# A change to a kernel

A Trainium2 kernel in raw Bass. Each change is traced through the code before it is run; then its result is given, and at the end why.

## The inputs

From the reference program:

~~~python
kernel_name = 'mk_flamingo_gated_d1_seqx_r4_5e4576'
~~~

The reference program's inputs, by name, type and shape:

~~~text
x: float32 [8, 512, 512]
ctx_2048: float32 [8, 1601, 512]
_lenS2: int32 [8]
g_xattn: float32 [1]
g_ffn: float32 [1]
L0_xattn_w_q: float32 [512, 512]
L0_xattn_b_q: float32 [512]
L0_xattn_w_k: float32 [512, 512]
L0_xattn_b_k: float32 [512]
L0_xattn_w_v: float32 [512, 512]
L0_xattn_b_v: float32 [512]
L0_xattn_w_k_img: float32 [512, 512]
L0_xattn_b_k_img: float32 [512]
L0_xattn_w_v_img: float32 [512, 512]
L0_xattn_b_v_img: float32 [512]
L0_xattn_w_o: float32 [512, 512]
L0_xattn_b_o: float32 [512]
L0_xattn_g_q: float32 [512]
L0_xattn_g_k: float32 [512]
L0_xattn_g_k_img: float32 [512]
L0_ffn_W1: float32 [2048, 512]
L0_ffn_b1: float32 [2048]
L0_ffn_W2: float32 [512, 2048]
L0_ffn_b2: float32 [512]
~~~

## The kernel

This version passes the check below. Parts that the changes do not touch are left out, as marked.

~~~python
from contextlib import ExitStack
import concourse.bass as bass
from concourse import mybir
ALU = mybir.AluOpType
ACT = mybir.ActivationFunctionType
AX = mybir.AxisListType
F32 = mybir.dt.float32
F32R = mybir.dt.float32r
BF16 = mybir.dt.bfloat16
I32 = mybir.dt.int32
RMAX = bass.bass_isa.ReduceOp.max
RADD = bass.bass_isa.ReduceOp.add
P = 128
B, SQ, D = 8, 512, 512
SK, NIMG = 1601, 257
NTXT = SK - NIMG
HD = 32
HG = P // HD
NG = D // P
# ... lines 20 to 24 left out
QT = SQ // P
SCALE = HD ** -0.5
# ... lines 27 to 31 left out
AUX = 5
class Names:
# ... lines 34 to 37 left out
    def banks(self, name, n):
        return self.ctx.enter_context(self.nc.psum_tensor(f"{self.prefix}_{name}", [P, n, 512], F32))
    def sem(self, name):
        return self.ctx.enter_context(self.nc.semaphore(f"{self.prefix}_{name}"))
def split_matmuls(nc, out, stat_hi, stat_lo, move_hi, move_lo, chunks):
    last = None
    for c in range(chunks):
        pairs = ((stat_hi, move_hi), (stat_hi, move_lo), (stat_lo, move_hi))
        for j, (s, m) in enumerate(pairs):
            last = nc.tensor.matmul(out, s(c), m(c), start=(c == 0 and j == 0),
                                    stop=(c == chunks - 1 and j == 2))
    return last
def repeat(nc, eng, start, end):
    return nc.Fori(start, end, engines=bass.OrderedEngineSet([eng.engine]), hint_back_edge=True)
def prepare_weights(nc, ident, sources, parts, tag):
    with ExitStack() as ctx:
        a = Names(nc, ctx, tag)
        nat = [a.sb(f"nat{w}", [P, NG, D]) for w in range(len(sources))]
        ps = a.banks("ps", 8)
# ... lines 57 to 71 left out
        def _(pe):
            pe.wait_ge(ident_set, 2)
            for n, (w, c) in enumerate(jobs):
# ... lines 75 to 78 left out
                for o in range(NG):
                    last = pe.transpose(ps[:, n % 8, o * P:(o + 1) * P], nat[w][:, o, c * P:(c + 1) * P], ident[:])
                last.then_inc(turned, 1)
# ... lines 82 to 95 left out
class Tile:
    def __init__(self, segs, s, i, k):
# ... lines 98 to 103 left out
        self.half = (base + k) // 2 + i * (seg.T // 2)
        self.next_half = (base + k + 1) // 2 + i * (seg.T // 2)
        before = 0
# ... lines 107 to 111 left out
        self.first = isinstance(self.n, int) and self.n == 0
        self.last = isinstance(self.n, int) and self.n == sum(x.n * x.T for x in segs) - 1
# ... lines 114 to 132 left out
def rstd_steps(dve, eng_col, ss, step, scale, eps, sq_done, sq_value, base, extra):
    V, R0, T1, T2, R = range(5)
    col = lambda c: eng_col[:, c:c + 1]
    dve.tensor_scalar(col(V), ss, scale, eps, ALU.mult, ALU.add).then_inc(step, 1)
    dve.wait_ge(sq_done, sq_value)
    dve.reciprocal(col(R0), col(5)).then_inc(step, 1)
    dve.wait_ge(step, base + 2)
    dve.scalar_tensor_tensor(col(T1), col(R0), col(R0), col(V), ALU.mult, ALU.mult).then_inc(step, 1)
    dve.wait_ge(step, base + 3)
    dve.tensor_scalar(col(T2), col(T1), -0.5, 1.5, ALU.mult, ALU.add).then_inc(step, 1)
    dve.wait_ge(step, base + 4)
    dve.scalar_tensor_tensor(col(R), col(T2), col(R0), extra, ALU.mult, ALU.mult).then_inc(step, 1)
    dve.wait_ge(step, base + 5)
    return col(R)
# ... lines 147 to 151 left out
class Token:
# ... lines 153 to 178 left out
    def at(self, step):
        return Token(self.i, self.k + step)
# ... lines 181 to 190 left out
def project(nc, ident, x, ctx_in, lens, weights, rows, scratch):
    kh_d, kl_d, v_d, qh_d, ql_d, aux_d = scratch
    TXT_FULL = 10
    REM = NTXT - TXT_FULL * P
# ... lines 195 to 198 left out
    with ExitStack() as ctx:
# ... lines 200 to 204 left out
        kn = [a.sb(f"kn{p}", [P, D]) for p in range(2)]
# ... lines 206 to 226 left out
        psx, psk, psv, pst = (a.banks(n, 2) for n in ("psx", "psk", "psv", "pst"))
# ... lines 228 to 233 left out
        S = {n: a.sem(n) for n in names}
# ... lines 235 to 237 left out
        def norm_of(t):
            u = t.at(AHEAD)
            return u if u.real and u.kind == "q" else None
        @block.sync
        def _(sp):
            def load(t):
# ... lines 244 to 248 left out
                elif kind == "txt":
                    k0 = NIMG + idx * P
                    sp.dma_start(xin[x4][:], ctx_in[i, k0:k0 + P, :]).then_inc(x_ready[x4], 16)
                elif kind == "q":
                    sp.dma_start(xin[x4][:], x[i, idx * P:(idx + 1) * P, :]).then_inc(x_landed[x4], 16)
                elif kind == "extra":
# ... lines 255 to 258 left out
            def store(t):
# ... lines 260 to 263 left out
                out_k = lambda dst, src, **how: sp.dma_start(dst, src, **how).then_inc(k_saved[p], 16)
                out_v = lambda dst, src: sp.dma_start(dst, src).then_inc(v_saved[t.vp], 16)
# ... lines 266 to 274 left out
                elif kind == "rem":
                    for r in range(2):
                        at = slice(r * REM, (r + 1) * REM)
                        out_k(khv[2 * idx + r, :, :, NTXT - REM:NTXT].bitcast(F32), h3[:, :, at])
                        out_k(klv[2 * idx + r, :, :, NTXT - REM:NTXT].bitcast(F32), l3[:, :, at])
                        out_v(vv[2 * idx + r, NTXT - REM:NTXT, :, :], v3[at])
                else:
                    k0 = idx * P + (NTXT if kind == "img" else 0)
                    out_k(khv[i, :, :, k0:k0 + P].bitcast(F32), h3)
                    out_k(klv[i, :, :, k0:k0 + P].bitcast(F32), l3)
                    out_v(vv[i, k0:k0 + P, :, :], v3)
            def step(t):
                u = t.at(AHEAD)
                if u.real:
                    load(u)
                if not early(t.n, 1):
                    store(t.at(-1))
# ... lines 292 to 324 left out
        def _(pe):
            def turn(dst, src, done):
                for c in range(NG):
                    last = pe.transpose(dst[:, c * P:(c + 1) * P], src[:, c * P:(c + 1) * P], ident[:])
                last.then_inc(done, 1)
# ... lines 330 to 334 left out
            def turn_k(t):
# ... lines 336 to 338 left out
                turn(pst[:, t.p, :], kn[t.p], S["tk_done"])
            def products(out, p, weight, chunks):
                hi, lo = weight
                for c in chunks:
                    s = slice(c * P, (c + 1) * P)
                    for j, (stay, move) in enumerate(((xh, hi), (xh, lo), (xl, hi))):
                        last = pe.matmul(out, stay[p][:, s], move[:, c, :], start=(c == 0 and j == 0), stop=(c == NG - 1 and j == 2))
                return last
            def step(t):
# ... lines 348 to 350 left out
                u = t.at(1)
                if u.real:
                    turn_x(u)
                before = None if early(n, 1) else t.at(-1)
# ... lines 355 to 371 left out
        def _(act):
# ... lines 373 to 383 left out
            def step(t):
# ... lines 385 to 387 left out
                u = t.at(1)
                if u.real:
                    high_x(u)
                before = None if early(n, 1) else t.at(-1)
# ... lines 392 to 394 left out
                act.activation(cols[p][:, 5:6], cols[p][:, 6:7], ACT.Sqrt, scale=1.0 / D, bias=RMS_EPS).then_inc(S["sq_done"], 1)
# ... lines 396 to 403 left out
                if q:
                    norm_sqrt(QT * q.i + q.idx, q.idx % 2)
                if not u.real:
                    finish_k(t)
            tokens(nc, act, step)
        @block.vector
        def _(dve):
            def norm_x(t):
                nq, p = QT * t.i + t.idx, t.idx % 2
                L, src = lcols[p], xin[t.x4]
                dve.wait_ge(x_landed[t.x4], 16 * (t.i + 1))
                r = layer_norm_rstd(dve, L, stats[p], src, S["ln_step"], 7 * nq, S["lnsq_done"], nq + 1)
                dve.tensor_scalar(src[:], src[:], L[:, 6:7], r, ALU.subtract, ALU.mult).then_inc(x_ready[t.x4], 16)
            def low_x(t):
                dve.wait_ge(S["xh_done"], t.n + 1)
                dve.tensor_tensor(xl[t.p][:], psx[:, t.p, :], xh[t.p][:].bitcast(F32), ALU.subtract).then_inc(S["xl_done"], 1)
            def low_k(t):
                p = t.p
                dve.wait_ge(S["kh_done"], t.n + 1)
                if not early(t.n, 2):
                    dve.wait_ge(k_saved[p], t.k_before)
                dve.tensor_tensor(kl[p][:], pst[:, p, :], kh[p][:].bitcast(F32), ALU.subtract).then_inc(S["kl_done"], 1)
            def step(t):
                p, n, kind = t.p, t.n, t.kind
                if early(n, 1):
                    low_x(t)
                u = t.at(1)
                if u.real:
                    low_x(u)
                before = None if early(n, 1) else t.at(-1)
                dve.wait_ge(S["mmk_done"], n + 1)
                dve.tensor_tensor(kb[p][:], psk[:, p, :], bias[group[kind]][:], ALU.add).then_inc(S["kb_done"], 1)
                dve.wait_ge(S["ss_done"], n + 1)
                live = one[:]
                if kind == "txt":
                    live = valid[:, bass.ds(t.i * TXT_FULL + t.idx, 1)]
                elif kind == "rem":
                    live = validr[:, t.idx:t.idx + 1]
                r = rstd_steps(dve, cols[p], cols[p][:, 6:7], S["step"], 1.0 / D, RMS_EPS, S["sq_done"], n + 1, 5 * n, live)
                if not early(n, 2):
                    dve.wait_ge(S["tk_done"], n - 1)
                dve.scalar_tensor_tensor(kn[p][:], kb[p][:], r, gain[group[kind]][:], ALU.mult, ALU.mult).then_inc(S["kn_done"], 1)
                if before:
                    low_k(before)
                q = norm_of(t)
                if q:
                    norm_x(q)
                if not u.real:
                    low_k(t)
            dve.wait_ge(S["const_in"], 16 * 8)
            dve.wait_ge(S["idx_set"], 5)
            dve.tensor_copy(len_f[:], len_i[:]).then_inc(S["len_set"], 1)
            dve.tensor_copy(idx_f[:], idx_i[:]).then_inc(S["len_set"], 1)
            dve.tensor_copy(kidx_f[:], kidx_i[:]).then_inc(S["len_set"], 1)
            dve.tensor_scalar(klen_f[:], klen_i[:], 0.0, None, ALU.max).then_inc(S["len_set"], 1)
            dve.wait_ge(S["len_set"], 4)
            for b in range(B):
                dve.tensor_scalar(valid[:, b * TXT_FULL:(b + 1) * TXT_FULL], idx_f[:, 0:TXT_FULL], len_f[:, b:b + 1], None,
                                  ALU.is_lt).then_inc(S["valid_set"], 1)
            for r in range(2):
                at = slice(r * REM, (r + 1) * REM)
                dve.tensor_tensor(validr[at, :], idx_f[at, TXT_FULL:].to_broadcast([REM, B // 2]),
                                  len_f[at, :].rearrange("p (j r) -> p r j", r=2)[:, r, :], ALU.is_lt).then_inc(S["valid_set"], 1)
            dve.wait_ge(S["valid_set"], B + 2)
            dve.tensor_scalar(aux[:, 0, 0:NTXT], kidx_f[:], klen_f[:], -MASKED, ALU.is_ge, ALU.mult).then_inc(S["aux_set"], 1)
            tokens(nc, dve, step)
class Group:
    def __init__(self, i, j):
        self.i, self.j = i, j
        self.G = 3 * i + j
        self.known = isinstance(i, int)
        self.first = self.known and self.G == 0
        self.last = self.known and self.G == GROUPS - 1
    def at(self, step):
        j = self.j + step
        return Group(self.i + (j // 3), j % 3)
    def below(self, n):
        return self.known and self.G < n
def attend(nc, scratch, out_t, b_v, b_v_img):
    kh_d, kl_d, v_d, qh_d, ql_d, aux_d = scratch
    ROWS = 3 * HD
    STACK = ROWS + AUX
    MROWS = ROWS + 1
# ... lines 487 to 493 stand in the diff
    IMG0 = 11
    LAST_PASS = [max(q for q in range(NPASS) if PASS[q][0] == t) for t in range(KT)]
    RING = 5
    SLOT = [0, 1, 2, 3, 4, 0, 1, 2, 0, 1, 2, 3, 4]
    TRIPLES = GROUPS // 3
    VT, ST, VI, SI = range(4)
    with ExitStack() as ctx:
        a = Names(nc, ctx, "at")
        kst = [a.sb(f"kst{p}", [STACK, HG, SK + 1], F32R) for p in range(3)]
        qst = [a.sb(f"qst{p}", [STACK, HG, SQ], F32R) for p in range(3)]
        vt = [a.sb(f"vt{p}", [P, KT, P]) for p in range(3)]
        probs = a.sb("probs", [P, RING, HG, SQ])
        ones = a.sb("ones", [P, HD])
        identb = a.sb("identb", [P, P], BF16)
        cm = a.sb("cm", [P, HG * QT, NCH - 1])
        top = a.sb("top", [P, HG * QT, 2])
        neg = a.sb("neg", [P, HG * QT, AUX], BF16)
        bv_in = a.sb("bv_in", [P, 2, NG])
        bv = a.sb("bv", [P, GROUPS])
        ev = a.sb("ev", [P, 4, SQ])
# ... lines 514 to 520 stand in the diff
        names = ("const_set bv_set st_done exp_done v_done s_done mx_full mx_free neg_step top_full top_copied "
                 "v_free s_free joined fin res_done saved const_dve").split()
        S = {n: a.sem(n) for n in names}
# ... lines 524 to 533 stand in the diff
            for j in range(3):
                body(Group(0, j))
            with repeat(nc, eng, 1, TRIPLES) as i:
                for j in range(3):
                    body(Group(i, j))
            for j in range(GROUPS - 3 * TRIPLES):
                body(Group(TRIPLES, j))
        @block.sync
        def _(sp):
            def load_stack(G):
                p, pair = G % 3, G // 2
                src_q = lambda d: d[G].bitcast(F32).rearrange("(h d) q -> d h q", d=HD)
                for r, d in enumerate((qh_d, ql_d, qh_d)):
                    sp.dma_start(qst[p][r * HD:(r + 1) * HD, :, :].bitcast(F32), src_q(d)).then_inc(q_in[p], 16)
                for h in range(HG):
                    for r, d in enumerate((kh_d, kh_d, kl_d)):
                        sp.dma_start(kst[p][r * HD:(r + 1) * HD, h, 0:SK].bitcast(F32),
                                     d[G, h * HD:(h + 1) * HD, :].bitcast(F32)).then_inc(k_in[p][h], 16)
                    sp.dma_start(kst[p][ROWS:STACK, h, 0:SK].bitcast(F32), aux_d[pair]).then_inc(k_in[p][h], 16)
            def load_values(G):
                p, full = G % 3, (KT - 1) * P
                sp.dma_start(vt[p][:, 0:KT - 1, :], v_d[G, 0:full, :].rearrange("(t k) d -> k t d", k=P)).then_inc(v_in[p], 16)
                sp.dma_start(vt[p][0:KLAST, KT - 1, :], v_d[G, full:SK, :]).then_inc(v_in[p], 16)
            def save(G):
                sp.wait_ge(S["res_done"], G + 1)
                sp.dma_start(out_t[G], res[:]).then_inc(S["saved"], 16)
            for r, src in enumerate((b_v, b_v_img)):
                sp.dma_start(bv_in[:, r, :], src.rearrange("(c p) -> p c", p=P), allow_slow_non_contiguous=True).then_inc(S["bv_set"], 16)
            sp.wait_ge(S["const_set"], NC)
            load_stack(0)
            load_values(0)
            load_stack(1)
            for G in range(GROUPS):
                if G + 2 < GROUPS:
                    if G:
                        sp.wait_ge(S["st_done"], NST * G)
                    load_stack(G + 2)
                if G + 1 < GROUPS:
                    if G >= 2:
                        sp.wait_ge(S["v_done"], NPASS * (G - 1))
                    load_values(G + 1)
                if G:
                    save(G - 1)
            save(GROUPS - 1)
            sp.wait_ge(S["saved"], 16 * GROUPS)
        @block.gpsimd
        def _(pool):
            pool.memset(ones[:], 1.0).then_inc(S["const_set"], 1)
            pool.memset(identb[:], 0.0).then_inc(S["const_set"], 1)
            pool.wait_ge(S["const_set"], 2)
            pool.affine_select(out=identb[:], in_=identb[:], compare_op=ALU.not_equal, fill=1.0, base=0,
                               pattern=[[-1, P]], channel_multiplier=1).then_inc(S["const_set"], 1)
            sets = [(kst[p][0:MROWS, :, SK:SK + 1], 0.0) for p in range(3)]
            sets += [(qst[p][ROWS:MROWS, :, :], 1.0) for p in range(3)]
            for n, (where, value) in enumerate(sets):
                pool.wait_ge(S["const_set"], 3 + n)
                pool.memset(where.bitcast(F32), value).then_inc(S["const_set"], 1)
            def join(G):
                pool.wait_ge(S["v_free"], 2 * G + 2)
                pool.wait_ge(S["s_free"], 2 * G + 2)
                if G:
                    pool.wait_ge(S["res_done"], G)
                pool.tensor_tensor(part[:, 0, :], ev[:, VT, :], ev[:, SI, :], ALU.mult).then_inc(S["joined"], 1)
                pool.tensor_tensor(part[:, 1, :], ev[:, VI, :], ev[:, ST, :], ALU.mult).then_inc(S["joined"], 1)
                pool.tensor_tensor(rl[:, 0, :], ev[:, ST, :], ev[:, SI, :], ALU.mult).then_inc(S["joined"], 1)
                pool.wait_ge(S["joined"], 4 * G + 2)
                pool.tensor_tensor(rl[:, 1, :], part[:, 0, :], part[:, 1, :], ALU.add).then_inc(S["joined"], 1)
            for G in range(GROUPS):
                join(G)
        @block.tensor
# ... lines 604 to 637 stand in the diff
                if q == 0:
                    pe.wait_ge(v_in[g.j], 32 * (g.i + 1))
                    if not g.first:
                        pe.wait_ge(S["v_free"], 2 * g.G)
                if q == IMG0:
                    pe.wait_ge(S["v_free"], 2 * g.G + 1)
                for h in range(HG):
                    cols = slice(h * HD, (h + 1) * HD)
                    done = pe.matmul(acc[cols, 0, :], vt[g.j][r0:r1, t, cols], probs[r0:r1, SLOT[t], h, :],
                                     start=q in (0, IMG0), stop=q in (IMG0 - 1, NPASS - 1))
                done.then_inc(S["v_done"], 1)
            def sums(g, q):
                t, r0, r1 = PASS[q]
                if q == 0 and not g.first:
                    pe.wait_ge(S["s_free"], 2 * g.G)
                if q == IMG0:
                    pe.wait_ge(S["s_free"], 2 * g.G + 1)
                for h in range(HG):
                    cols = slice(h * HD, (h + 1) * HD)
# ... lines 657 to 684 stand in the diff
            for q in (12, 13):
                values(g, q)
# ... lines 687 to 695 stand in the diff
                if kind == VT and not g.first:
                    act.wait_ge(S["joined"], 4 * g.G)
                if kind in (VT, VI):
                    act.wait_ge(S["v_done"], NPASS * g.G + last)
                    act.activation(ev[:, kind, :], acc[:, 0, :], ACT.Copy).then_inc(S["v_free"], 1)
                else:
                    act.wait_ge(S["s_done"], NPASS * g.G + last)
                    act.activation(ev[:, kind, :], acc[:, 1, :], ACT.Copy).then_inc(S["s_free"], 1)
            def ring(g, t):
                earlier = [u for u in range(t) if SLOT[u] == SLOT[t]]
                if earlier:
                    act.wait_ge(S["s_done"], NPASS * g.G + LAST_PASS[earlier[-1]] + 1)
                elif not g.first:
                    u = max(u for u in range(KT) if SLOT[u] == SLOT[t])
                    act.wait_ge(S["s_done"], NPASS * g.at(-1).G + LAST_PASS[u] + 1)
            def body(g):
                for t in range(KT):
                    kn = keys(t)
                    for h in range(HG):
# ... lines 715 to 724 stand in the diff
                            if (t, h) == (1, 1):
                                evacuate(g.at(-1), SI)
                        if (t, h) == (11, 3):
                            evacuate(g, VT)
# ... lines 729 to 752 stand in the diff
                dve.tensor_scalar(nv[:, :, :, 0], top[:], -1.0, None, ALU.mult).then_inc(S["neg_step"], 1)
                dve.wait_ge(S["neg_step"], 3 * w.G + 2)
                dve.scalar_tensor_tensor(nv[:, :, :, 1], top[:], -1.0, nv[:, :, :, 0], ALU.mult, ALU.subtract).then_inc(S["neg_step"], 1)
            def finish(g):
                dve.wait_ge(S["joined"], 4 * g.G + 4)
                dve.reciprocal(part[:, 1, :], rl[:, 0, :]).then_inc(S["fin"], 1)
                dve.scalar_tensor_tensor(part[:, 0, :], rl[:, 0, :], bv[:, bass.ds(g.G, 1)], rl[:, 1, :], ALU.mult, ALU.add).then_inc(S["fin"], 1)
                dve.wait_ge(S["fin"], 2 * g.G + 2)
                if not g.first:
                    dve.wait_ge(S["saved"], 16 * g.G)
# ... lines 763 to 769 stand in the diff
                    finish(g.at(-1))
            dve.memset(neg[:], 1.0).then_inc(S["const_dve"], 1)
            dve.wait_ge(S["const_dve"], 1)
            dve.wait_ge(S["bv_set"], 32)
# ... lines 774 to 780 stand in the diff
            finish(Group(TRIPLES, GROUPS - 1 - 3 * TRIPLES))
def residual(nc, ident, x, out_t, wo, b_o, g_xattn, x2_d, nh_d, nl_d):
    segs = [Seg("o", B, QT, 3)]
    otv = out_t.rearrange("(b c) d q -> b d c q", c=NG)
    with ExitStack() as ctx:
        a = Names(nc, ctx, "rs")
        two = lambda name, shape, dt=F32: [a.sb(f"{name}{p}", shape, dt) for p in range(2)]
        oin, xin, scaled, x2, xn = (two(n, [P, D]) for n in ("oin", "xin", "scaled", "x2", "xn"))
        oh, ol, nh, nl = (two(n, [P, D], F32R) for n in ("oh", "ol", "nh", "nl"))
        L, stats = two("cols", [P, 16]), two("stats", [P, 6])
        gate, gate_in, bo, gated_bo = a.sb("gate", [P, 1]), a.sb("gate_in", [P, 1]), a.sb("bo", [P, D]), a.sb("gated_bo", [P, D])
        pso, psn = a.banks("pso", 2), a.banks("psn", 2)
        landed = [a.sem(f"landed{p}") for p in range(2)]
        stored = [a.sem(f"stored{p}") for p in range(2)]
        names = "const_in gate_done bo_done oh_done ol_done mm_done scaled_done x2_done step sq_done xn_done turned nh_done nl_done".split()
        S = {n: a.sem(n) for n in names}
        block = ctx.enter_context(nc.Block())
        early = lambda n: isinstance(n, int) and n < 2
        @block.sync
        def _(sp):
            sp.dma_start(gate_in[:], g_xattn.partition_broadcast(P)).then_inc(S["const_in"], 16)
            sp.dma_start(bo[:], b_o.partition_broadcast(P)).then_inc(S["const_in"], 16)
            def load(t):
                p = t.par
                if not early(t.n):
                    sp.wait_ge(S["ol_done"], t.n - 1)
                    sp.wait_ge(S["scaled_done"], t.n - 1)
                rows = slice(t.k * P, (t.k + 1) * P)
                sp.dma_start(oin[p].rearrange("d (c q) -> d c q", c=NG), otv[t.i, :, :, rows]).then_inc(landed[p], 16)
                sp.dma_start(xin[p][:], x[t.i, rows, :]).then_inc(landed[p], 16)
            walk(sp, segs, load)
        @block.tensor
        def _(pe):
            def turn(t):
                p = t.par
                pe.wait_ge(S["xn_done"], t.n + 1)
                if not early(t.n):
                    pe.wait_ge(S["nl_done"], t.n - 1)
                for c in range(NG):
                    last = pe.transpose(psn[:, p, c * P:(c + 1) * P], xn[p][:, c * P:(c + 1) * P], ident[:])
                last.then_inc(S["turned"], 1)
            def step(t):
                p = t.par
                pe.wait_ge(S["ol_done"], t.n + 1)
                if not early(t.n):
                    pe.wait_ge(S["scaled_done"], t.n - 1)
                oc = lambda part: (lambda c: part[p][:, c * P:(c + 1) * P])
                wc = lambda part: (lambda c: part[:, c, :])
                split_matmuls(nc, pso[:, p, :], oc(oh), oc(ol), wc(wo[0]), wc(wo[1]), NG).then_inc(S["mm_done"], 1)
                if not t.first:
                    turn(t.prev())
                if t.last:
                    turn(t)
            walk(pe, segs, step)
        @block.scalar
        def _(act):
            def high_o(p, n, half):
                act.wait_ge(landed[p], 32 * (half + 1))
                if not early(n):
                    act.wait_ge(S["mm_done"], n - 1)
                act.activation(oh[p][:], oin[p][:], ACT.Copy).then_inc(S["oh_done"], 1)
            def finish(t):
                p = t.par
                act.wait_ge(S["turned"], t.n + 1)
                if not early(t.n):
                    act.wait_ge(stored[p], t.stored_before)
                act.activation(nh[p][:], psn[:, p, :], ACT.Copy).then_inc(S["nh_done"], 1)
            def store(t):
                p, rows = t.par, slice(t.k * P, (t.k + 1) * P)
                act.dma_start(x2_d[t.i, rows, :], x2[p][:]).then_inc(stored[p], 16)
                act.wait_ge(S["nl_done"], t.n + 1)
                for part, dst in ((nh, nh_d), (nl, nl_d)):
                    act.dma_start(dst[t.i, :, :, rows].bitcast(F32),
                                  part[p].bitcast(F32).rearrange("d (c q) -> d c q", c=NG)).then_inc(stored[p], 16)
            def step(t):
                p, n = t.par, t.n
                if t.first:
                    high_o(0, 0, 0)
                if not t.last:
                    high_o(1 - p, n + 1, t.next_half)
                act.wait_ge(S["step"], 7 * n + 3)
                act.activation(L[p][:, 5:6], L[p][:, 9:10], ACT.Sqrt, bias=0.0).then_inc(S["sq_done"], 1)
                if not t.first:
                    finish(t.prev())
                    store(t.prev())
                if t.last:
# ... lines 867 to 874 left out
        def _(dve):
# ... lines 876 to 882 left out
            def step(t):
                p, n = t.par, t.n
                if t.first:
                    low_o(0, 0)
                if not t.last:
# ... lines 888 to 899 left out
                if not t.first:
                    low_n(t.prev())
                if t.last:
# ... lines 903 to 925 left out
def ternarize(nc, w1, w2, t1, t2, alpha):
    NT = 16
    with ExitStack() as ctx:
# ... lines 929 to 933 left out
        identb = a.sb("identb", [P, P], BF16)
        top = a.sb("top", [P, 2, NT])
        m = a.sb("m", [P, 2, 8])
        sums = a.sb("sums", [P, 2, 3, NT])
        part = a.sb("part", [P, 2, 3])
        total = a.sb("total", [P, 2, 3])
        ps = a.banks("ps", 8)
        names = "ident_set rowmax allmax step t_done sum_done summed turned evac0 evac1 a_step".split()
        S = {n: a.sem(n) for n in names}
# ... lines 943 to 945 left out
        def bank(n, half):
            return ps[:, n % 8, half * 256:(half + 1) * 256].bitcast(BF16)
        def dst(n, half):
            j = 2 * n + half
# ... lines 950 to 957 left out
        def _(pool):
            pool.memset(identb[:], 0.0).then_inc(S["ident_set"], 1)
            pool.wait_ge(S["ident_set"], 1)
            pool.affine_select(out=identb[:], in_=identb[:], compare_op=ALU.not_equal, fill=1.0, base=0,
# ... lines 962 to 969 left out
        def _(dve):
            for w in range(2):
                dve.wait_ge(w_in[w], 16)
                dve.tensor_reduce(top[:, w, :], nat[w][:], AX.X, ALU.max, apply_absolute_value=True).then_inc(S["rowmax"], 1)
                dve.wait_ge(S["rowmax"], 2 * w + 1)
                dve.reduce_max(m[:, w, 0:1], top[:, w, :], AX.X).then_inc(S["rowmax"], 1)
            for w in range(2):
# ... lines 977 to 980 left out
                for t in range(NT):
# ... lines 982 to 984 left out
                    dve.tensor_scalar(below[:, t % 2, :], nat[w][:, t, :], m[:, w, 3:4], 0.0, ALU.is_lt, ALU.add,
                                      accum_out=sums[:, w, 0, t:t + 1]).then_inc(S["t_done"], 1)
                    dve.wait_ge(S["t_done"], 3 * n + 1)
                    dve.scalar_tensor_tensor(tern[w][:, t, :], nat[w][:, t, :], m[:, w, 2:3], below[:, t % 2, :], ALU.is_gt,
                                             ALU.subtract, accum_out=sums[:, w, 1, t:t + 1]).then_inc(S["t_done"], 1)
                    dve.wait_ge(S["t_done"], 3 * n + 2)
                    dve.scalar_tensor_tensor(prod[:, t % 2, :], tern[w][:, t, :], 1.0, nat[w][:, t, :], ALU.mult, ALU.mult,
                                             accum_out=sums[:, w, 2, t:t + 1]).then_inc(S["t_done"], 1)
                dve.wait_ge(S["t_done"], 3 * NT * (w + 1))
                dve.tensor_reduce(part[:, w, :], sums[:, w, :, :], AX.X, ALU.add).then_inc(S["sum_done"], 1)
# ... lines 995 to 1004 left out
            for n in range(8, 16):
                dve.wait_ge(S["turned"], n + 1)
                for half in range(2):
                    last = dve.tensor_copy(dst(n, half), bank(n, half))
                last.then_inc(S["evac1"], 1)
        @block.tensor
        def _(pe):
            pe.wait_ge(S["ident_set"], 2)
            for n in range(16):
                if n >= 8:
                    pe.wait_ge(S["evac0"], n - 7)
                for half in range(2):
                    j = 2 * n + half
                    for q in range(4):
# ... lines 1019 to 1027 left out
                        last = pe.transpose(bank(n, half)[:, q * P:(q + 1) * P], src, identb[:])
                last.then_inc(S["turned"], 1)
        @block.scalar
        def _(act):
            for n in range(8):
                act.wait_ge(S["turned"], n + 1)
                for half in range(2):
                    last = act.activation(dst(n, half), bank(n, half), ACT.Copy)
                last.then_inc(S["evac0"], 1)
def feed_forward(nc, nh_d, nl_d, t1, t2, alpha, b1, b2, y_all, y_top):
    segs = [Seg("f", B // 2, 2, 0)]
    RING = 4
    with ExitStack() as ctx:
# ... lines 1041 to 1046 left out
        psa, psy = a.banks("psa", RING), a.banks("psy", QT)
        x_in = [a.sem(f"x_in{p}") for p in range(2)]
        names = "const_in up_done gelu_done hh_done hl_done down_done y_done y_topped".split()
        S = {n: a.sem(n) for n in names}
# ... lines 1051 to 1063 left out
        def _(pe):
            def step(t):
                p, n = t.par, t.n
                def down(f):
                    r, N = f % RING, NF * n + f
                    pe.wait_ge(S["hl_done"], N + 1)
                    if f == 0 and not early(n, 1):
                        pe.wait_ge(S["y_done"], QT * n)
                    for j, part in enumerate((hh, hl)):
                        for q in range(QT):
                            last = pe.matmul(psy[:, q, :], part[:, r, q * P:(q + 1) * P], t2[:, f, :],
                                             start=(f == 0 and j == 0), stop=(f == NF - 1 and j == 1))
                    last.then_inc(S["down_done"], 1)
                pe.wait_ge(x_in[p], 32 * (t.half + 1))
                for f in range(NF):
# ... lines 1079 to 1081 left out
                    for c in range(NG):
                        for j, part in enumerate((xh, xl)):
                            last = pe.matmul(psa[:, r, :], t1[:, c, f * P:(f + 1) * P], part[p][:, c, :],
                                             start=(c == 0 and j == 0), stop=(c == NG - 1 and j == 1))
                    last.then_inc(S["up_done"], 1)
# ... lines 1087 to 1092 left out
        def _(act):
            def step(t):
                for f in range(NF):
# ... lines 1096 to 1099 left out
                    act.activation(h[:, r, :], psa[:, r, :], ACT.Gelu, bias=b1c[:, f:f + 1], scale=alpha[:, 0:1]).then_inc(S["gelu_done"], 1)
# ... lines 1101 to 1103 left out
        def _(dve):
            def step(t):
# ... lines 1106 to 1115 left out
                for q in range(QT):
                    dve.scalar_tensor_tensor(y_all[:, bass.ds(QT * n + q, 1), :], psy[:, q:q + 1, :], alpha[:, 1:2],
                                             b2r[:].rearrange("p (o d) -> p o d", o=1), ALU.mult, ALU.add).then_inc(S["y_done"], 1)
                dve.wait_ge(S["y_done"], QT * (n + 1))
                dve.tensor_reduce(y_top[:, bass.ds(QT * n, QT)], y_all[:, bass.ds(QT * n, QT), :], AX.X, ALU.max,
# ... lines 1121 to 1124 left out
def quantize(nc, x2_d, y_all, y_top, g_ffn, out):
    segs = [Seg("z", B // 2, 2, 1)]
    with ExitStack() as ctx:
        a = Names(nc, ctx, "qz")
        x2 = [a.sb(f"x2{p}", [P, QT, D]) for p in range(2)]
        level = [a.sb(f"level{p}", [P, QT, D]) for p in range(2)]
        res = [a.sb(f"res{p}", [P, QT, D]) for p in range(2)]
# ... lines 1132 to 1136 left out
        S = {n: a.sem(n) for n in names}
# ... lines 1138 to 1140 left out
        mine = lambda t: y_all[:, bass.ds(QT * t.n, QT), :]
# ... lines 1142 to 1154 left out
        def _(act):
# ... lines 1156 to 1158 left out
            def step(t):
# ... lines 1160 to 1163 left out
                if not t.first:
                    store(t.prev())
                if t.last:
# ... lines 1167 to 1173 left out
        def _(dve):
# ... lines 1175 to 1178 left out
            def add(t):
                p = t.par
                dve.wait_ge(S["level_done"], t.n + 1)
                dve.wait_ge(landed[p], 16 * (t.half + 1))
# ... lines 1183 to 1185 left out
            def step(t):
                clip(t)
                if not t.first:
                    add(t.prev())
                if t.last:
                    add(t)
            dve.reduce_max(c[:, 0:1], y_top[:], AX.X).then_inc(S["rowmax"], 1)
# ... lines 1193 to 1200 left out
def flamingo_block(nc, x, ctx_in, lens, g_xattn, g_ffn, w_q, b_q, w_k, b_k, w_v, b_v, w_k_img, b_k_img, w_v_img, b_v_img,
# ... lines 1202 to 1205 left out
    v_d = dram("values", [GROUPS, SK, P], F32)
# ... lines 1207 to 1211 left out
    with ExitStack() as whole:
        ident = whole.enter_context(nc.sbuf_tensor("ident", [P, P], F32))
# ... lines 1214 to 1224 left out
        with ExitStack() as ctx:
            t1 = ctx.enter_context(nc.sbuf_tensor("t1", [P, NG, FF], F32R))
            t2 = ctx.enter_context(nc.sbuf_tensor("t2", [P, NF, D], F32R))
            alpha = ctx.enter_context(nc.sbuf_tensor("alpha", [P, 2], F32))
            ternarize(nc, w1, w2, t1, t2, alpha)
            y_all = ctx.enter_context(nc.sbuf_tensor("y_all", [P, B * QT, D], F32))
            y_top = ctx.enter_context(nc.sbuf_tensor("y_top", [P, B * QT], F32))
# ... lines 1232 to 1237 left out
def kernel(**inputs):
# ... lines 1239 to 1244 left out
    for name in _INS:
        v = _np.ascontiguousarray(inputs[name])
        arrays[f"in_{name}_dram"] = v
        args.append(nc.dram_tensor(f"in_{name}_dram", v.shape, _mybir.dt.from_np(v.dtype), kind="ExternalInput").ap())
    args.append(nc.dram_tensor("out_0_dram", (B, SQ, D), _mybir.dt.float32, kind="ExternalOutput").ap())
# ... lines 1250 to 1252 left out
~~~

## The check

Each version is built for the chip and then run in the instruction-level simulator with its race detector on. The run must end, and the outputs must be finite and agree with the reference within bounds. A version can fail by a data race, a semaphore race, a deadlock, NaN or inf, wrong values, a read of memory that it has not written, or a refusal by the build. The simulator fills memory that was never written with NaN and refuses most reads of bytes that still belong to an earlier tile.

## Change 1, to the kernel above

~~~diff
--- before.py
+++ after.py
@@ -487,7 +487,7 @@
     HALF = 64
     CH = [(0, 448), (448, 448), (896, 448), (NTXT, NIMG)]
     NCH = len(CH)
-    NPAIR = 2 * QT * NCH
+    NMAX = HG * QT * NCH
     NST = KT * HG
     PASS = [(t, 0, P) for t in range(10)] + [(10, 0, HALF), (11, 0, P), (10, HALF, P), (12, 0, KLAST)]
     NPASS = len(PASS)
@@ -514,7 +514,7 @@
         rl = a.sb("rl", [P, 2, SQ])
         part = a.sb("part", [P, 2, SQ])
         res = a.sb("res", [P, SQ])
-        st, mx, acc = a.banks("st", 2), a.banks("mx", 4), a.banks("acc", 2)
+        st, mx, acc = a.banks("st", 3), a.banks("mx", 3), a.banks("acc", 2)
         k_in = [[a.sem(f"k_in{p}{h}") for h in range(HG)] for p in range(3)]
         q_in = [a.sem(f"q_in{p}") for p in range(3)]
         v_in = [a.sem(f"v_in{p}") for p in range(3)]
@@ -524,10 +524,12 @@
         block = ctx.enter_context(nc.Block())
         NC = 2 + 1 + 6
         plan = {}
-        places = [(t, h) for t in range(11) for h in (1, 1, 2, 3, 3, 3)]
-        for n in range(2 * NPAIR):
-            plan.setdefault(places[n], []).append((n // 2, n % 2))
-        TOPS = (12, 3)
+        places = [(t, at) for t in range(11) for at in ("start", 0, 1, "middle", 2, 3)]
+        for n in range(NMAX):
+            plan.setdefault(places[n], []).append(n)
+        top_at = {(12, 1): (0, 1, 2), (12, 3): (3,)}
+        mx_bank = lambda w, n: (2 * w.j + n) % 3
+        st_bank = lambda g, t, h: (g.j + t + h) % 3
         def keys(t):
             return P if t < KT - 1 else KLAST
         def groups(eng, body):
@@ -604,34 +606,34 @@
         def _(pe):
             def scores(g, t, h):
                 kn, n = keys(t), NST * g.G + HG * t + h
-                if t == 0 and h % 2 == 0:
-                    pe.wait_ge(S["top_copied"], 2 * g.G + h // 2 + 1)
-                if not (g.first and t == 0 and h < 2):
-                    pe.wait_ge(S["exp_done"], n - 1)
-                pe.matmul(st[0:kn, h % 2, :], kst[g.j][:, h, t * P:t * P + kn], qst[g.j][:, h, :],
+                if t == 0:
+                    pe.wait_ge(S["top_copied"], HG * g.G + h + 1)
+                if not (g.first and t == 0 and h < 3):
+                    pe.wait_ge(S["exp_done"], n - 2)
+                pe.matmul(st[0:kn, st_bank(g, t, h), :], kst[g.j][:, h, t * P:t * P + kn], qst[g.j][:, h, :],
                           start=True, stop=True).then_inc(S["st_done"], 1)
-            def maxima(w, m, r):
-                j, qt, kc = m // (QT * NCH), m // NCH % QT, m % NCH
+            def maxima(w, m):
+                h, qt, kc = m // (QT * NCH), m // NCH % QT, m % NCH
                 k0, kn = CH[kc]
                 kn += kn % 2
-                h, bank, M = 2 * j + r, 2 * (m % 2) + r, NPAIR * w.G + m
-                if m == 0 and r == 0:
+                if m == 0:
                     pe.wait_ge(q_in[w.j], 48 * (w.i + 1))
                 if m % (QT * NCH) == 0:
                     pe.wait_ge(k_in[w.j][h], 64 * (w.i + 1))
-                if r == 0 and not (w.first and m < 2):
-                    pe.wait_ge(S["mx_free"], M - 1)
-                    if m < 2:
-                        pe.wait_ge(S["top_copied"], 2 * w.G - 1 + m)
-                pe.matmul(mx[:, bank, 0:kn], qst[w.j][0:MROWS, h, qt * P:(qt + 1) * P], kst[w.j][0:MROWS, h, k0:k0 + kn],
-                          start=True, stop=True).then_inc(S["mx_full"], 1)
-            def tops(w, half):
-                if half == 0:
+                if m >= 3:
+                    pe.wait_ge(S["mx_free"], NMAX * w.G + m - 2)
+                elif not w.first:
+                    pe.wait_ge(S["top_copied"], HG * w.G - 2 + m)
+                pe.matmul(mx[:, mx_bank(w, m), 0:kn], qst[w.j][0:MROWS, h, qt * P:(qt + 1) * P],
+                          kst[w.j][0:MROWS, h, k0:k0 + kn], start=True, stop=True).then_inc(S["mx_full"], 1)
+            def tops(w, h):
+                if h == 0:
                     pe.wait_ge(S["neg_step"], 3 * (w.G + 1))
-                for r in range(2):
-                    for qt in range(QT):
-                        done = pe.matmul(mx[ROWS:STACK, 2 * half + r, qt * P:(qt + 1) * P],
-                                         neg[:, (2 * half + r) * QT + qt, :], identb[:], start=True, stop=True)
+                if h == 3:
+                    pe.wait_ge(S["top_copied"], HG * w.G + 1)
+                for qt in range(QT):
+                    done = pe.matmul(mx[ROWS:STACK, mx_bank(w, NMAX + h), qt * P:(qt + 1) * P],
+                                     neg[:, h * QT + qt, :], identb[:], start=True, stop=True)
                 done.then_inc(S["top_full"], 1)
             def values(g, q):
                 t, r0, r1 = PASS[q]
@@ -657,28 +659,32 @@
                     done = pe.matmul(acc[cols, 1, :], ones[r0:r1, :], probs[r0:r1, SLOT[t], h, :],
                                      start=q in (0, IMG0), stop=q in (IMG0 - 1, NPASS - 1))
                 done.then_inc(S["s_done"], 1)
+            def ahead(g, t, at):
+                if not g.last:
+                    for m in plan.get((t, at), []):
+                        maxima(g.at(1), m)
+                    for h in top_at.get((t, at), []):
+                        tops(g.at(1), h)
             def body(g):
                 for t in range(KT):
-                    for h in range(HG):
+                    ready = [(g, t - 1)] if t else [] if g.first else [(g.at(-1), 12), (g.at(-1), 13)]
+                    ahead(g, t, "start")
+                    for h in (0, 1):
                         scores(g, t, h)
-                        if not g.last:
-                            for m, r in plan.get((t, h), []):
-                                maxima(g.at(1), m, r)
-                            if (t, h) == TOPS:
-                                for half in range(2):
-                                    tops(g.at(1), half)
-                        if h % 2 and (t or not g.first):
-                            for q in ([t - 1] if t else [12, 13]):
-                                if h == 1:
-                                    values(g if t else g.at(-1), q)
-                                else:
-                                    sums(g if t else g.at(-1), q)
+                        ahead(g, t, h)
+                    for of, q in ready:
+                        values(of, q)
+                    ahead(g, t, "middle")
+                    for h in (2, 3):
+                        scores(g, t, h)
+                        ahead(g, t, h)
+                    for of, q in ready:
+                        sums(of, q)
             pe.wait_ge(S["const_set"], NC)
-            for m in range(NPAIR):
-                for r in range(2):
-                    maxima(Group(0, 0), m, r)
-            for half in range(2):
-                tops(Group(0, 0), half)
+            for m in range(NMAX):
+                maxima(Group(0, 0), m)
+            for h in range(HG):
+                tops(Group(0, 0), h)
             groups(pe, body)
             g = Group(TRIPLES, GROUPS - 1 - 3 * TRIPLES)
             pe.wait_ge(S["exp_done"], NST * GROUPS)
@@ -687,9 +693,9 @@
                 sums(g, q)
         @block.scalar
         def _(act):
-            def copy_top(w, half):
-                act.wait_ge(S["top_full"], 2 * w.G + half + 1)
-                act.activation(qst[w.j][ROWS:STACK, 2 * half:2 * half + 2, :], mx[ROWS:STACK, 2 * half:2 * half + 2, :],
+            def copy_top(w, h):
+                act.wait_ge(S["top_full"], HG * w.G + h + 1)
+                act.activation(qst[w.j][ROWS:STACK, h, :], mx[ROWS:STACK, mx_bank(w, NMAX + h), :],
                                ACT.Copy).then_inc(S["top_copied"], 1)
             def evacuate(g, kind):
                 last = IMG0 if kind in (VT, ST) else NPASS
@@ -715,10 +721,10 @@
                         act.wait_ge(S["st_done"], NST * g.G + HG * t + h + 1)
                         if h == 0:
                             ring(g, t)
-                        act.activation(probs[0:kn, SLOT[t], h, :], st[0:kn, h % 2, :], ACT.Exp, scale=SCALE).then_inc(S["exp_done"], 1)
-                        if not g.last and (t, h) == TOPS:
-                            for half in range(2):
-                                copy_top(g.at(1), half)
+                        act.activation(probs[0:kn, SLOT[t], h, :], st[0:kn, st_bank(g, t, h), :], ACT.Exp, scale=SCALE).then_inc(S["exp_done"], 1)
+                        if not g.last:
+                            for k in top_at.get((t, h), []):
+                                copy_top(g.at(1), k)
                         if not g.first:
                             if (t, h) == (0, 3):
                                 evacuate(g.at(-1), VI)
@@ -729,24 +735,23 @@
                         if (t, h) == (12, 1):
                             evacuate(g, ST)
             act.wait_ge(S["const_set"], NC)
-            for half in range(2):
-                copy_top(Group(0, 0), half)
+            for h in range(HG):
+                copy_top(Group(0, 0), h)
             groups(act, body)
             for kind in (VI, SI):
                 evacuate(Group(TRIPLES, GROUPS - 1 - 3 * TRIPLES), kind)
         @block.vector
         def _(dve):
             def reduce(w, m):
-                j, qt, kc = m // (QT * NCH), m // NCH % QT, m % NCH
-                kn, slot = CH[kc][1], m % 2
-                by_head = lambda tile, c: tile.rearrange("p (j r q) c -> p j q r c", r=2, q=QT)[:, j, qt, :, c]
-                dve.wait_ge(S["mx_full"], 2 * (NPAIR * w.G + m + 1))
-                dst = by_head(top, 1) if kc == NCH - 1 else by_head(cm, kc)
-                dve.tensor_reduce(dst, mx[:, 2 * slot:2 * slot + 2, 0:kn], AX.X, ALU.max).then_inc(S["mx_free"], 1)
+                h, qt, kc = m // (QT * NCH), m // NCH % QT, m % NCH
+                col = h * QT + qt
+                dve.wait_ge(S["mx_full"], NMAX * w.G + m + 1)
+                dst = top[:, col, 1:2] if kc == NCH - 1 else cm[:, col, kc:kc + 1]
+                dve.tensor_reduce(dst, mx[:, mx_bank(w, m), 0:CH[kc][1]], AX.X, ALU.max).then_inc(S["mx_free"], 1)
             def negate(w):
-                dve.wait_ge(S["mx_free"], NPAIR * (w.G + 1))
+                dve.wait_ge(S["mx_free"], NMAX * (w.G + 1))
                 if not w.first:
-                    dve.wait_ge(S["top_full"], 2 * w.G)
+                    dve.wait_ge(S["top_full"], HG * w.G)
                 dve.tensor_reduce(top[:, :, 0:1], cm[:], AX.X, ALU.max).then_inc(S["neg_step"], 1)
                 dve.wait_ge(S["neg_step"], 3 * w.G + 1)
                 nv = neg[:, :, 1:5].rearrange("p c (k s) -> p c k s", s=2)
@@ -763,7 +768,7 @@
                 dve.tensor_tensor(res[:], part[:, 0, :], part[:, 1, :], ALU.mult).then_inc(S["res_done"], 1)
             def body(g):
                 if not g.last:
-                    for m in range(NPAIR):
+                    for m in range(NMAX):
                         reduce(g.at(1), m)
                     negate(g.at(1))
                 if not g.first:
@@ -774,7 +779,7 @@
             for b in range(B):
                 dve.tensor_tensor(bv[:, b * NG:(b + 1) * NG], bv_in[:, 0, :], bv_in[:, 1, :], ALU.add).then_inc(S["const_dve"], 1)
             dve.wait_ge(S["const_dve"], 1 + B)
-            for m in range(NPAIR):
+            for m in range(NMAX):
                 reduce(Group(0, 0), m)
             negate(Group(0, 0))
             groups(dve, body)
~~~

### Trace

**Step 1. The diff, hunk by hunk.**
- Hunk 1: `NPAIR` (32 pairs) becomes `NMAX = HG * QT * NCH` = 4·4·4 = 64 single maxima.
- Hunk 2: PSUM `st` goes from 2 to 3 banks and `mx` from 4 to 3; `acc` keeps 2.
- Hunk 3: `plan` is keyed by (t, at), with "start" and "middle" added; `top_at`, `mx_bank` and `st_bank` are new.
- - Hunk 4: `scores`, `maxima` and `tops` on PE get new banks and thresholds on `top_copied`, `exp_done` and `mx_free`.
- Hunk 5: the PE body is reordered through `ahead` and `ready`, and the prologue has 64 maxima and 4 tops.
- Hunks 6 to 8: ACT `copy_top` works per head, exp reads `st_bank`, and the prologue copies four heads.
- Hunks 8 to 10: DVE `reduce` works on one bank, with new counts in `negate` and the loops.

**Step 2. PSUM space and plan.** The banks are 3+3+2 = 8, the size of PSUM. `places` has 11·6 = 66 entries for 64 maxima, so the last maximum sits at (10, "middle"). Every `places[n]` exists.

**Step 3. Does `mx_bank` rotate without a break?** Each group uses 64+4 = 68 numbers, and 68 mod 3 = 2, which matches `2 * w.j`. Three groups use 204, which is 0 mod 3, so the loop's return to j = 0 fits. The previous user of a bank is always three numbers back.
- m = 3 waits `mx_free` ≥ 64G+1, so reduce 0 is done; m = 63 waits 64G+61, so reduce 60 is done.
- m = 0 of a later group follows number 65, which is tops head 1. Its copy brings `top_copied` to 4(G−1)+2 = 4G−2, exactly `HG * w.G - 2 + m`. m = 2 needs head 3, count 4G, and that fits as well.
- tops heads 0 to 2 follow maxima 61 to 63. `neg_step` ≥ 3(G+1) comes after `dve.wait_ge(S["mx_free"], NMAX * (w.G + 1))`.
- tops head 3 follows tops head 0, closed by `pe.wait_ge(S["top_copied"], HG * w.G + 1)`.

The `mx` banks are therefore ordered against both DVE and ACT.

**Step 4. `st` banks.** The score number is n = 52G+4t+h. With 52 mod 3 = 1 and 4 mod 3 = 1, n mod 3 equals (j+t+h) mod 3, so `st_bank` rotates too. The previous user is n−3. Its exp brings `exp_done` to n−2, exactly the new wait. Only the first three scores skip it. The bank itself is safe.

**Step 5. Reduce and negate.** For m = 0, col = 0 and dst is `cm[:, 0, 0:1]`; for m = 3, kc = 3 and dst is `top[:, 0, 1:2]`; for m = 63, col = 15 and dst is `top[:, 15, 1:2]`. All 16 columns and three chunks are written, and `tops` reads `neg[:, h * QT + qt, :]` in the same order. `mx_full` now counts one per maximum and `reduce` waits 64G+m+1. `negate` may rewrite `neg` after `top_full` ≥ 4G, the end of the previous group's four tops. The operands stay fp32 PSUM reads on VectorE, which are legal.

**Step 6. Can the new order deadlock?** At (12,1) PE issues scores, then tops 0, 1 and 2. ACT does exp (12,1), then copies 0 to 2. PE's tops 3 comes after scores (12,3) and needs only copy 0. scores (12,3) needs exp (12,0), already ahead of those copies on ACT. Then evacuate ST needs `s_done` for pass 10, issued at the end of t = 11. values pass 11 needs `v_free` from (11,3). No cycle appears. scores of the next group at h = 3 wait for copy 3, which follows exp (12,3) on ACT, and tops 3 is already issued by PE.

**Step 7. What else did the old `exp_done` wait protect?** The old threshold n−1 did two jobs. `values(g, t-1)` reads `probs[r0:r1, SLOT[t], h, :]` for all four heads, and its body contains only waits on `v_in` and `v_free`. It has no `exp_done` wait. The order against exp must come from some other wait that PE has passed, such as the scores wait just before it.

Old, at scores (t,1): n−1 = 52G+4t, meaning all exps of tile t−1 were done.

New, at scores (t,1): n−2 = 52G+4t−1. For G = 0, t = 1, n = 5 this is `exp_done` ≥ 3. That covers exps (0,0), (0,1) and (0,2), but not (0,3).

PE then runs `ahead(g, 1, 1)` and `values(g, 0)`. Its fourth matmul reads `probs[0:128, 0, 3, :]`, which ACT's exp (0,3) writes.

**Step 8. Does some other wait order exp (0,3) before that read?**
- The maxima at (1,"start"), (1,0) and (1,1) wait on `mx_free`, incremented by DVE. Each of those reduces waits only on `mx_full` from PE, so ACT is not in the chain. For groups 0 and 1 `k_in` and `q_in` come from loads whose only gate is `const_set`, which Pool increments.
- `values` with q = 0 in the first group skips `v_free`, since `g.first` holds, and `v_in` comes from DMA.
- PE's queue order says nothing about ACT's completion; engines meet only at semaphores.

Nothing closes it. `probs` has no initial memset in the printed code either, so if the read came early in the first group it would meet bytes that no exp has written.

**Step 9. Other trips.** For G = 0, t = 6: n = 25, wait 23, so exp 23, that is (5,3), is not covered. `values(g, 5)` has q = 5 and no wait of its own, so it is the same race. For later groups q = 0 is covered by `v_free` ≥ 2G, because ACT evacuates VI after exp (0,3). q = 11 is covered by `v_free` ≥ 2G+1 after exp (11,3). At t = 0 of a later group, pass 13 reads tile 12 head 3, while the waits give exps up to (12,2) and copy 1 from (12,1), so it is open.

`sums` follows scores (t,3): n−2 = 52G+4t+1, so the whole of tile t−1 is covered. The final tail waits `exp_done` for `NST * GROUPS` and is safe.

**Step 10. Slot reuse in `probs`.** `ring` waits on `s_done` of the last pass over a slot, and values of that pass precede sums on PE, where matmuls complete in program order. The write-after-read side holds.

**Step 11. Weighing.** The bank rotations, the counts and the progress of the engines all hold. The fault is the read of head 3 by `values`: relaxing `exp_done` from n−1 to n−2 suits three `st` banks but drops the edge from exp (t−1,3) to `values(g, t-1)`. It is unordered on every schedule from group 0, t = 1 onward. The race detector should report it as a read on PE against a write on ACT of the same SBUF bytes. An unwritten read or NaN depends on timing and ranks below that. The forecast is a data race.

Verdict before the run: it fails with a data race (chance of passing: 4 in 100).

### Result

The version failed with a data race.

~~~text
RaceCondition: Single-core race (core 0)
READ(at_probs) without proper synchronization with prior op WRITE(at_probs) which is Activation instruction #693, but this READ is only synchronized with Activation instructions through #692.
Prior Instruction I-10458 : ACT Activation wait:S[at_st_done]>=4 out=[dt.float32@at_probs_set+1536:[[10240, 128], [1, 512]]] in=[dt.float32@at_st_set:[[1536, 128], [1, 512]], 0, 0.1767766952966369, 0] func=ActivationFunctionType.Exp  update:S[at_exp_done]++1
Current Instruction I-6842 :  PE Matmult out=[dt.float32@at_acc_set+98304:[[1024, 32], [1, 512]]] in=[dt.float32@at_probs_set+1536:[[10240, 128], [1, 512]], dt.float32@at_vt0_set+96:[[1664, 128], [1, 32]]] start_tensor_calc=True stop_tensor_calc=False tile_size=(128, 32) tile_position=(0, 96)  update:S[at_v_done]++1
~~~

## Trying a fix

Step 7 found this: ACT #693 is exp (0,3), the WRITE of `at_probs`; the PE READ by I-6842, head 3 of `values(g, 0)`, is synchronized only through #692. Let `values` itself wait for its whole tile, which also covers Step 9's later passes and keeps three-bank scores.

~~~diff
--- before.py
+++ after.py
@@ -638,4 +638,5 @@
             def values(g, q):
                 t, r0, r1 = PASS[q]
+                pe.wait_ge(S["exp_done"], NST * g.G + HG * (t + 1))
                 if q == 0:
                     pe.wait_ge(v_in[g.j], 32 * (g.i + 1))
~~~

The count `NST * g.G + HG * (t + 1)` covers all four exps of the tile read, including tile 12 across a group boundary; `sums` follows in PE order. Their scores are already issued, and ACT needs no result of that values pass before those exps, so no cycle appears. The remaining risk is a second fault that the early stop hid in the rotated `mx` banks or `top_copied` counts, though recounting them shows none. Chance of passing: 89 in 100.

The patched version passed the check.

The run confirms that one wait in `values` closes the reported pair and that no second fault showed; the patched version was not run on a chip. It cures the fault. It gives up only starting `values` before the tile's fourth exp; the three banks and the rotation stay. For passes 11 and 12, for pass 0 of later groups, and for pass 13 of every group but the last but one, it repeats order that other waits already give. No other place needs mending.

## Why change 1 failed

The deciding rule, from the Trainium skill's architecture page, is that engines run in parallel and synchronize only through semaphores. Before the change, the `exp_done` threshold n − 1 in `scores` protected the st bank and, unstated, the read in `values` that follows on PE. A chip could read stale or unwritten probabilities whenever PE gets ahead of ACT (not run).

The trace in hindsight. The forecast was right, by the right cause, and step 7 decided it.

Step 9 is false in "At t = 0 of a later group, pass 13 reads tile 12 head 3, while the waits give exps up to (12,2) and copy 1". When the group is not the last, `ahead(g, 0, 1)` issues maximum m = 2 of group G+1 before `values`. It waits `top_copied` ≥ 4(G+1) − 2 + 2 = 4G + 4, which is copy 3 of group G, issued by ACT after exp (12,3) of group G−1. Only the last group, which skips the maxima, leaves pass 13 open. The patched version closes it, since every pass now waits for its own tile's four exps.

The result settles step 8's search for another edge.

To carry over. When a wait is relaxed, for instance because a bank ring is deepened, list every later access on that engine that leaned on the old threshold, such as a read of the producer's output, and recount each against the new number and the other waits before it.
